# A change to a kernel

A Trainium2 kernel in raw Bass. Each change is traced through the code before it is run; then its result is given, and at the end why.

## The inputs

The reference program's inputs, by name, type and shape:

~~~text
x: float32 [1250, 512]
src: int32 [20000]
dst: int32 [20000]
edge_attr_4: float32 [20000, 4]
edge_attr_8: float32 [20000, 8]
L0_gnn_Wq: float32 [512, 512]
L0_gnn_Wk: float32 [512, 512]
L0_gnn_Wv: float32 [512, 512]
L0_gnn_Wo: float32 [512, 512]
L0_gnn_ln1_g: float32 [512]
L0_gnn_ln1_b: float32 [512]
L0_gnn_ln2_g: float32 [512]
L0_gnn_ln2_b: float32 [512]
L0_gnn_W1: float32 [512, 256]
L0_gnn_b1: float32 [256]
L0_gnn_W2: float32 [256, 512]
L0_gnn_b2: float32 [512]
L0_ffn_gate_w: float32 [8, 512]
L0_ffn_gate_b: float32 [8]
L0_ffn_w1: float32 [8, 512, 2048]
L0_ffn_b1: float32 [8, 2048]
L0_ffn_w2: float32 [8, 2048, 512]
L0_ffn_b2: float32 [8, 512]
L1_gnn_W_up0: float32 [128, 128]
L1_gnn_W_up1: float32 [128, 128]
L1_gnn_W_mlp1: float32 [8, 64]
L1_gnn_W_mlp2: float32 [64, 64]
L1_gnn_W_mlp3: float32 [64, 64]
L1_gnn_W_mlp4: float32 [64, 512]
L1_gnn_W_out0: float32 [256, 128]
L1_gnn_W_out1: float32 [256, 128]
L1_ffn_Wr_sp: float32 [512, 8]
L1_ffn_br_sp: float32 [8]
L1_ffn_Wr_fq: float32 [512, 8]
L1_ffn_br_fq: float32 [8]
L1_ffn_Ws1: float32 [512, 256]
L1_ffn_bs1: float32 [256]
L1_ffn_Ws2: float32 [256, 512]
L1_ffn_bs2: float32 [512]
L1_ffn_W1_sp: float32 [8, 512, 256]
L1_ffn_b1_sp: float32 [8, 256]
L1_ffn_W2_sp: float32 [8, 256, 512]
L1_ffn_b2_sp: float32 [8, 512]
L1_ffn_W1_fq: float32 [8, 512, 256]
L1_ffn_b1_fq: float32 [8, 256]
L1_ffn_W2_fq: float32 [8, 256, 512]
L1_ffn_b2_fq: float32 [8, 512]
~~~

## The kernel

This version passes the check below. Parts that the changes do not touch are left out, as marked.

~~~python
import math
from contextlib import ExitStack
import concourse.bass as bass
from concourse import mybir
F32 = mybir.dt.float32
F16 = mybir.dt.float16
F32R = mybir.dt.float32r
I32 = mybir.dt.int32
U32 = mybir.dt.uint32
ALU = mybir.AluOpType
ACT = mybir.ActivationFunctionType
X_AXIS = mybir.AxisListType.X
NODES, DIM, EDGES = 1250, 512, 20000
P = 125
TILES = NODES // P
KC = DIM // 128
HEADS, DK = 8, 64
LANES, EPP = 128, 1
HALFB, BLOCKS, REGIONS, REGION, CRING = 64, 2 * TILES, 4, 1024, 12
# ... lines 20 to 23 left out
BATCH = 16
# ... lines 25 to 34 left out
CHUNKS = [(0, 512), (512, 512), (1024, NODES - 1024)]
EXPERTS = 8
CAP0 = int(1.2 * NODES / EXPERTS)
ROWS0 = CAP0 + 1
SPLIT = 32
HALF0 = ROWS0 // 2
HALF0_PARTS = ((0, HALF0 // 16 * 16), (HALF0 // 16 * 16, HALF0))
TILE_PARTS = ((0, P // 8 * 8), (P // 8 * 8, P))
HID0 = 2048
MC0 = HID0 // 128
EXTRA = 8
WIDE_ROW = DIM + EXTRA
# ... lines 47 to 54 left out
        self.engine, self.done, self.n = engine, done, 0
# ... lines 56 to 59 left out
def gnn_moe_gnn_moe(nc, I, out):
# ... lines 61 to 65 left out
    def tile_in(stack):
        return lambda name, shape, dt=F32: stack.enter_context(nc.sbuf_tensor(fresh(name), shape, dt))
    def bank_in(stack):
        return lambda name, shape, dt=F32: stack.enter_context(nc.psum_tensor(fresh(name), shape, dt))
    finished = []
    def sems_in(stack):
        def allocate(*names):
            handles = [nc.alloc_semaphore(name=fresh(n)) for n in names]
            stack.callback(finished.extend, handles)
            return handles
        return allocate
# ... lines 77 to 82 left out
    def dram(name, shape, dt=F32):
        return nc.dram_tensor(name, shape, dt, kind="Internal").ap()
    rec_dram = dram("rec_dram", (SLOTS, REC))
# ... lines 86 to 93 stand in the diff
    with top:
        sb = tile_in(top)
        X128 = sb("X", [128, TILES, DIM])
        X = X128[0:P]
        FT = sb("FT", [128, KC, NODES])
        ident = sb("ident", [128, 128])
        ones = sb("ones", [128, 128])
        before = sb("before", [128, 128])
        earlier = sb("earlier", [128, 128])
# ... lines 103 to 107 left out
        def front(KT, V, turnI, spotI, endI):
            with ExitStack() as st:
# ... lines 110 to 116 left out
                stats_done, root_done, applied, turned, turned_moved = sems_in(st)(
                    "ln_stats", "ln_root", "ln_applied", "x_turned", "turned_moved")
                done, moved, upper_moved, v_moved = sems_in(st)(
# ... lines 120 to 131 left out
                base, grp = sb("base", [LANES, BLOCKS]), sb("grp", [LANES, BLOCKS])
# ... lines 133 to 146 left out
                stats, mv = sb("stats", [P, TILES, 6]), sb("mv", [P, TILES, 2])
# ... lines 148 to 152 left out
                jobs = [(which, j, c0, cn) for which in range(2) for j in range(KC) for c0, cn in CHUNKS]
# ... lines 154 to 159 left out
                with nc.Block() as block:
                    @block.sync
                    def _(sp):
# ... lines 163 to 176 left out
                        sp.dma_start(X[0:120], x_rows[0:120]).then_inc(x_in, 16)
                        sp.dma_start(X[120:P], x_rows[120:P]).then_inc(x_in, 16)
                        for i, name in enumerate(("L0_gnn_Wq", "L0_gnn_Wk", "L0_gnn_Wv")):
# ... lines 180 to 185 stand in the diff
                            zeros_in += fill_zeros(sp, target[NODES:NODES + 128, :], zeroed)
                        for j in range(KC):
                            sp.wait_ge(moved, (j + 1) * len(CHUNKS))
# ... lines 189 to 192 left out
                        sp.wait_ge(zeroed, zeros_in)
                    @block.gpsimd
                    def _(pool):
# ... lines 196 to 205 left out
                        nc.gpsimd.iota(numbers[:], pattern=[[1, GROUPS]], base=0, channel_multiplier=0,
                                       allow_small_or_imprecise_dtypes=True)
                        nc.gpsimd.iota(count[:], pattern=[[1, 128]], base=0, channel_multiplier=0,
                                       allow_small_or_imprecise_dtypes=True)
                        nc.gpsimd.iota(zeros[:, DIM + 4:WIDE_ROW], pattern=[[0, 4]], base=NODES, channel_multiplier=1,
                                       allow_small_or_imprecise_dtypes=True)
                        nc.gpsimd.memset(zeros[:, 0:DIM + 4], 0.0).then_inc(consts, 1)
                        pool.wait_ge(consts, 1)
                        nc.gpsimd.affine_select(out=before[:], in_=before[:], compare_op=ALU.is_ge, fill=1.0,
                                                base=0, pattern=[[-1, 128]], channel_multiplier=1)
                        nc.gpsimd.affine_select(out=ident[:], in_=ident[:], compare_op=ALU.not_equal, fill=1.0,
                                                base=0, pattern=[[-1, 128]], channel_multiplier=1)
                        nc.gpsimd.affine_select(out=earlier[:], in_=earlier[:], compare_op=ALU.is_ge, fill=1.0,
                                                base=0, pattern=[[1, 128]], channel_multiplier=-1).then_inc(consts, 1)
# ... lines 220 to 401 left out
                mv = sb("mv", [P, TILES, 2])
# ... lines 403 to 448 left out
        def turning(stack, src, dst, chunks, ready=None):
            chunks = chunks or [lambda t, k=k: src[:, t, 128 * k:128 * (k + 1)] for k in range(KC)]
            ps = bank_in(stack)("ps", [128, 4, 512])
            turned, moved = sems_in(stack)("turned", "moved")
# ... lines 453 to 622 left out
                S = sb("S", [P, 2, NODES])
# ... lines 624 to 685 left out
                        def step(r, par, h, earlier, after):
                            i = 2 * r + par
                            n = HEADS * i + h
                            if after >= 2:
                                pe.wait_ge(masked, n + 2)
                                ahead = (HEADS * par + h + 2) // HEADS
                                scores(ahead % 2, (h + 2) % HEADS, r + 1 + ahead // 2)
                            if earlier >= 2:
                                if h % 2 == 0:
                                    pe.wait_ge(copied, 2 * n)
                                if h == 2:
                                    pe.wait_ge(normed, i + 1)
                                values(par if h >= 2 else 1 - par, (h // 2 - 1) % PAIRS, h % 2)
                                if h == 1:
                                    spread_inverse(1 - par, i)
                            if after >= 1:
                                pe.wait_ge(copied, 2 * (n + 1))
                                pe.wait_ge(probs_ready, n + 2)
                                turn((h + 1) % HEADS)
# ... lines 705 to 747 left out
                        def step(r, par, h, earlier, after):
                            i = 2 * r + par
                            n = HEADS * i + h
                            if after >= 2:
                                dve.wait_ge(turned, 2 * (n + 1))
                                ahead = (HEADS * par + h + 2) // HEADS
                                mask(n + 2, ahead % 2, (h + 2) % HEADS, r + 1 + ahead // 2)
                            if h == 1 and earlier >= 2:
                                normalise(i - 1, 1 - par)
                            if after >= 1:
                                if earlier >= 3:
                                    dve.wait_ge(valued, pairs_before(r, par, h))
                                copy(n + 1, h + 1)
                            if h == 3 and i + 1 < TILES:
                                deepen(i + 1)
                            if h == HEADS - 1:
                                dve.wait_ge(probs_ready, n + 1)
                                nc.vector.reciprocal(rz[:], z[:, par, :]).then_inc(inverse, 1)
                                nc.vector.tensor_scalar(has[:], mx[:, par, h:h + 1], 1e20, None, ALU.is_lt).then_inc(inverse, 1)
                                dve.wait_ge(inverse, 3 * i + 2)
                                nc.vector.tensor_scalar(rz_wide[:], rz[:].unsqueeze(2).to_broadcast([P, HEADS, DK]),
                                                        has[:], None, ALU.mult).then_inc(inverse, 1)
# ... lines 770 to 792 left out
                        def step(r, par, h, earlier, after):
                            n = 2 * HEADS * r + HEADS * par + h
                            if h == 1 and earlier >= 2:
                                lift(2 * r + par - 1, 1 - par)
                            if after >= 2:
                                ahead = (HEADS * par + h + 2) // HEADS
                                exp(n + 2, ahead % 2, (h + 2) % HEADS)
                            if after >= 1:
                                if earlier >= 3:
                                    act.wait_ge(valued, pairs_before(r, par, h))
                                copy(n + 1, h + 1)
# ... lines 804 to 821 left out
                mixed, stats1, root1, steps, normed1 = sems_in(st)("mixed", "stats1", "root1", "steps", "normed1")
# ... lines 823 to 834 left out
                st6, mv = sb("st6", [P, 3, 6]), sb("mv", [P, 3, 2, 2])
# ... lines 836 to 1088 left out
        def edge_inputs(stack):
# ... lines 1090 to 1097 left out
            def load(sp):
# ... lines 1099 to 1108 left out
        def edge_layers(stack, inputs, banks):
# ... lines 1110 to 1113 left out
            stored = sems_in(stack)(*[f"hidden_stored{b}" for b in range(4)])
# ... lines 1115 to 1123 left out
            def on_pe(pe, step):
# ... lines 1125 to 1144 left out
            def on_act(act, step):
# ... lines 1146 to 1152 left out
                else:
                    if stage == 3 and batch >= 4:
                        act.wait_ge(stored[batch % 4], 16 * (batch // 4))
                    dst = (h1[:, x, 0:cols], h2[:, x, 0:cols], h3[:, batch % 4, 0:cols])[stage - 1]
                    nc.scalar.activation(dst, banks[x][:, 0:cols], ACT.Silu, scale=scales[stage - 1]).then_inc(out[x], 1)
            def store(sp, batch):
                cols = 64 * min(8, ETILES - 8 * batch)
                sp.wait_ge(out[batch % 2], 4 * (batch // 2) + 4)
                sp.dma_start(h3_dram[:, 512 * batch:512 * batch + cols], h3[:, batch % 4, 0:cols]).then_inc(stored[batch % 4], 16)
            def all_stored(sp):
# ... lines 1163 to 1169 stand in the diff
                    "place_steps", "nodes_numbered", "w8_ready", "turned", "first_out", "second_out", "compared", "ranked")
                upper_in, lower_in, unit_in, rows_in, owned, own_ready, bases_ready, slot_steps, sent = sems_in(st)(
                    "upper_in", "lower_in", "unit_in", "rows_in", "owned", "own_ready", "bases_ready", "slot_steps", "rows_sent")
                idxF = sb("idxF", [P, TILES, 2])
                oh = sb("oh", [P, 2, TILES, EXPERTS])
                w8, tmp, routed = (sb("w8", [P, TILES, EXPERTS]), sb("tmp", [P, TILES, EXPERTS]),
                                   sb("routed", [P, TILES, EXPERTS]))
# ... lines 1177 to 1187 stand in the diff
                ps = pb("ps", [128, 2, 2048])
                wide = [P, TILES, EXPERTS]
                OWN = 1280
                layer_pe, layer_act, store_hidden, all_stored = edge_layers(st, edges, [ps[:, x, 1536:2048] for x in range(2)])
                LAYERS = 8 * -(-ECHUNKS // 2)
                FIRST, SECOND = 8, 24
                with nc.Block() as block:
                    @block.sync
                    def _(sp):
# ... lines 1197 to 1203 stand in the diff
                        column = zeros[:SPLIT + EXPERTS, 0:1]
                        nc.gpsimd.tensor_copy(unit[:], column.to_broadcast([SPLIT + EXPERTS, EXPERTS]))
                        nc.gpsimd.tensor_copy(w8T[:], column.to_broadcast([SPLIT + EXPERTS, NODES])).then_inc(zeroed, 1)
# ... lines 1207 to 1213 stand in the diff
                            step(nc.gpsimd.tensor_tensor(mine, parts[:, t, :, 0], parts[:, t, :, 1], ALU.add))
                            step(nc.gpsimd.tensor_tensor(mine, mine, parts[:, t, :, 2], ALU.add))
                            step(nc.gpsimd.tensor_scalar(kept[:, t, :], mine, CAP0 - 0.5, None, ALU.is_lt))
                            step(nc.gpsimd.tensor_tensor(mine, mine, base[:, t, :], ALU.add))
# ... lines 1218 to 1220 left out
                            for c in range(2):
                                pool.indirect_dma_start(
                                    out=xin0, out_offset=bass.IndirectOffsetOnAxis(ap=slot_in[:, t, c:c + 1], axis=0),
                                    in_=N[:, t, :], in_offset=None).then_inc(sent, 16)
                        pool.wait_ge(sent, 16 * 2 * TILES)
# ... lines 1226 to 1232 stand in the diff
                        for c in range(2):
                            step(nc.vector.tensor_tensor(oh[:, c], e8, idxF[:, :, c:c + 1].to_broadcast(wide), ALU.is_equal))
                        step(nc.vector.tensor_tensor(routed[:], oh[:, 0], oh[:, 1], ALU.add))
                        step(nc.vector.tensor_scalar(routed[:], routed[:], -1.0, None, ALU.add))
                        step(nc.vector.tensor_tensor(w8[:], oh[:, 0], best[:, :, 0:1].to_broadcast(wide), ALU.mult))
# ... lines 1238 to 1240 left out
                        dve.sem_inc(w8_ready, 1)
                        dve.wait_ge(zeroed, 1)
                        for first in (0, SPLIT):
                            rows = slice(first, first + EXPERTS)
                            nc.vector.tensor_copy(unit[rows, :], ident[rows, rows]).then_inc(unit_in, 1)
                        dve.wait_ge(numbered, 1)
                        step(nc.vector.tensor_copy(nodeF[:], node[:]))
# ... lines 1248 to 1253 stand in the diff
                                                w8T[0:EXPERTS, :].bitcast(F32).rearrange("e (t n) -> e t n", n=P), ALU.subtract
                                                ).then_inc(lower_in, 1)
                        for c, copied in enumerate((first_out, second_out)):
# ... lines 1257 to 1263 left out
                        dve.sem_inc(own_ready, 1)
                        for n in range(2 * TILES):
# ... lines 1266 to 1269 left out
                            if t > 0:
                                nc.vector.tensor_scalar(junk[:, n % 2, 0:P * t], full[:, 0:P * t], mine, None, ALU.is_ge, ALU.add,
                                                        accum_out=parts[:, t, c, 0:1])
                            nc.vector.tensor_scalar(junk[:, n % 2, P * t:NODES], full[:, P * t:NODES], mine, None,
                                                    ALU.is_gt, ALU.add, accum_out=parts[:, t, c, 1:2])
# ... lines 1275 to 1287 stand in the diff
                            layer_pe(pe, step)
# ... lines 1289 to 1291 left out
                        for c in range(2):
# ... lines 1293 to 1296 left out
                            last.then_inc(turned, 1)
# ... lines 1298 to 1337 left out
        def fill_zeros(sp, target, zeroed):
            starts = range(0, target.shape[0], 128)
            for r in starts:
                m = min(128, target.shape[0] - r)
                sp.dma_start(target[r:r + m, :], zeros[:m, 0:target.shape[1]]).then_inc(zeroed, 16)
            return 16 * len(starts)
        def row_scatter(stack, src, slots, choices, target):
            (sent,) = sems_in(stack)("rows_sent")
            def program(pool):
                for t in range(TILES):
                    for c in range(choices):
                        pool.indirect_dma_start(
                            out=target, out_offset=bass.IndirectOffsetOnAxis(ap=slots[:, t, c:c + 1], axis=0),
                            in_=src[:, t, :], in_offset=None).then_inc(sent, 16)
                pool.wait_ge(sent, 16 * TILES * choices)
            return program
        def first_weights(stack):
            sb = tile_in(stack)
            W1, W2 = sb("W1_0", [128, KC, HID0]), sb("W2_0", [128, MC0, DIM])
            w1_loaded, w2_loaded, b_loaded = sems_in(stack)("w1_loaded0", "w2_loaded0", "b_loaded")
            b1raw, b2raw = sb("b1raw", [EXPERTS * MC0, 128]), sb("b2raw", [EXPERTS * KC, 128])
            def load(sp):
# ... lines 1360 to 1363 left out
            return (W1, W2, w1_loaded, w2_loaded, b1raw, b2raw, b_loaded), load
        def experts0(first):
            with ExitStack() as st:
                sb, pb = tile_in(st), bank_in(st)
# ... lines 1368 to 1384 stand in the diff
                hid = sb("hid", [128, MC0, ROWS0])
                hid_ps, y_ps, turn_ps = pb("hid_ps", [128, 4, 512]), pb("y_ps", [128, 2, 512]), pb("turn_ps", [128, 2, 512])
                with nc.Block() as block:
                    def load_rows(sp, e, b):
                        rows = xin0[bass.ds(e * ROWS0, ROWS0), :].rearrange("(c p) d -> p c d", p=HALF0)
                        for p0, p1 in HALF0_PARTS:
                            sp.dma_start(xe[b][p0:p1], rows[p0:p1]).then_inc(x_loaded[b], 16)
# ... lines 1392 to 1398 left out
                    def _(sp):
# ... lines 1400 to 1403 left out
                        with sp.Fori(0, EXPERTS // 2 - 1) as r:
# ... lines 1405 to 1435 stand in the diff
                        nc.tensor.transpose(y_ps[:, 0, 0:EXPERTS * MC0], b1raw[:], ident[:])
                        nc.tensor.transpose(y_ps[:, 1, 0:EXPERTS * KC], b2raw[:], ident[:EXPERTS * KC, :EXPERTS * KC]
                                            ).then_inc(b_turned, 1)
                        pe.wait_ge(b_ready, 2)
                        pe.sem_inc(back_moved, 2)
                        def turn(r, b):
                            e = 2 * r + b
                            pe.wait_ge(x_loaded[b], 32 * (r + 1))
                            for c in range(2):
                                if not (isinstance(r, int) and e == 0):
                                    pe.wait_ge(back_moved, 2 * (e - 1) + c + 1)
# ... lines 1447 to 1450 left out
                        def back(e, x_tiles):
                            pe.wait_ge(y_moved, KC * (e + 1))
# ... lines 1453 to 1494 left out
                    def _(act):
                        act.wait_ge(b_turned, 1)
                        nc.scalar.activation(b1T[:], y_ps[:, 0, 0:EXPERTS * MC0], ACT.Copy).then_inc(b_ready, 1)
                        nc.scalar.activation(b2T[:], y_ps[:, 1, 0:EXPERTS * KC], ACT.Copy).then_inc(b_ready, 1)
# ... lines 1499 to 1505 left out
                        def hidden(e):
                            for m in range(MC0):
                                act.wait_ge(hid_done, MC0 * e + m + 1)
                                nc.scalar.activation(hid[:, m, :], hid_ps[:, m % 4, 0:ROWS0], ACT.Gelu,
                                                     bias=b1T[:, bass.ds(e * MC0 + m, 1)]).then_inc(hid_moved, 1)
                        rows_in(0)
                        with act.Fori(0, EXPERTS - 1) as e:
                            hidden(e)
                            rows_in(e + 1)
# ... lines 1515 to 1565 stand in the diff
                def turn(t):
                    pe.wait_ge(normed, t + 1)
                    if t >= 1:
                        pe.wait_ge(moved, t)
# ... lines 1570 to 1572 left out
                    last.then_inc(turned, 1)
                def mix(t):
                    pe.wait_ge(moved, t + 1)
                    if t >= 2:
                        pe.wait_ge(rows_out, t - 1)
# ... lines 1578 to 1580 left out
                    last.then_inc(mixed, 1)
                pe.wait_ge(wup_in, 32)
# ... lines 1583 to 1587 left out
            def on_act(act):
# ... lines 1589 to 1603 left out
                def lift(t):
                    act.wait_ge(mixed, t + 1)
                    nc.scalar.activation(out_rows[:, t, :], up_ps[t % 2][:P, :], ACT.Copy, scale=1.0 / math.sqrt(MUL)).then_inc(rows_out, 1)
# ... lines 1607 to 1616 left out
            def on_dve(dve, between):
                step = Chain(dve, steps)
                def scale(t):
                    dve.wait_ge(root_done, t + 1)
# ... lines 1621 to 1644 stand in the diff
            LOOPS = (len(SIZES) - 1) // 2
            OHY, SUMS, LAG = 4, 4, 2
            with ExitStack() as st:
# ... lines 1648 to 1651 left out
                arrived = sems_in(st)(*[f"rows_arrived{t}" for t in range(BATCH)])
                h3_in = sems_in(st)("hidden_in0", "hidden_in1")
                (w_loaded, w_scaled, cleared, local, weighed, products, summed, taken, idx_ready, numbered, one_hots, weighted,
                 tick) = sems_in(st)(
# ... lines 1656 to 1661 left out
                idx = sb("idx", [128, 2, BATCH], I32)
                rows = sb("rows", [128, BATCH, DIM])
                lane = sb("lane", [128, HALFB])
                oh, ohy = sb("oh", [128, 2, BATCH, HALFB]), sb("ohy", [128, OHY, 4, HALFB])
# ... lines 1666 to 1672 stand in the diff
                        for par in range(2):
                            body(2 * r + par, par, BATCH)
# ... lines 1675 to 1679 left out
                    return SIZES[g + 1] if g + 1 < len(SIZES) else 0
                with nc.Block() as block:
# ... lines 1682 to 1688 stand in the diff
                        for c in range(ECHUNKS):
                            if c == 2:
                                store_rows(sp)
# ... lines 1692 to 1695 left out
                    @block.gpsimd
                    def _(pool):
# ... lines 1698 to 1704 stand in the diff
                            nc.gpsimd.tensor_copy(idx[:, par, 0:tiles], srcI[:, bass.ds(BATCH * g, tiles)]).then_inc(idx_ready, 1)
                            pool.wait_ge(idx_ready, g + 2)
                            pool.sem_inc(tick, 1)
                            for t in range(tiles):
                                pool.wait_ge(products, BATCH * g + t + 1)
                                pool.sem_inc(tick, 1)
                                pool.indirect_dma_start(
                                    out=rows[:, t, :], out_offset=None, in_=up_dram,
                                    in_offset=bass.IndirectOffsetOnAxis(ap=idx[:, par, t:t + 1], axis=0)
                                ).then_inc(arrived[t], 16)
                        rounds(pool, gather)
                    @block.tensor
                    def _(pe):
# ... lines 1718 to 1726 left out
                        def sum_tile(t):
                            first, last_of = t % EPP == 0, t % EPP == EPP - 1
# ... lines 1729 to 1795 left out
                        def between(t):
                            if t < 2:
                                first = CLEARED_BY_DVE + 2 * t
                                nc.vector.memset(MSG[:, first:first + 2, :], 0.0).then_inc(cleared, 1)
                            elif t == LATE:
                                dve.wait_ge(recs_loaded, 16)
                                nc.vector.tensor_copy(srcI[:], RECS[:, :, 0]).then_inc(idx_ready, 1)
                                nc.vector.memset(local_dst[:, GROUPS:, :], -1.0)
                                nc.vector.tensor_tensor(local_dst[:, 0:GROUPS], RECS[:, :, 1].rearrange("p (g t) -> p g t", t=EPP),
                                                        low[:].unsqueeze(2).to_broadcast([128, GROUPS, EPP]), ALU.subtract
                                                        ).then_inc(local, 1)
                            elif t == LATE + 1:
                                dve.wait_ge(w_loaded, 32)
                                nc.vector.tensor_scalar(W4[:], W4[:], SILU_2MOM / math.sqrt(EHID), None, ALU.mult).then_inc(w_scaled, 1)
                                dve.wait_ge(w_scaled, 1)
                                nc.vector.tensor_scalar(W4[:, 384:512], W4[:, 384:512], 1 / math.sqrt(3), None, ALU.mult
                                                        ).then_inc(w_scaled, 1)
                            elif t == LATE + 2:
                                dve.wait_ge(numbered, 1)
                                dve.wait_ge(local, 1)
                                mark(0, 0, BATCH)
# ... lines 1817 to 1861 left out
                st6, mv = sb("st6", [P, TILES, 6]), sb("mv", [P, TILES, 2])
# ... lines 1863 to 2148 left out
        def bank_weights(stack, bank, up=None):
# ... lines 2150 to 2160 left out
        def tile_biases(stack, expertI):
            RING = 5
# ... lines 2163 to 2180 left out
        def experts1(expertI, first, space, N_rows, slots_of_second, biases, shared_stored, result):
            KEPT, FETCHED = 4, 5
            RING, (b1_in, b1B, load_b1), (b2_in, b2B, load_b2) = biases
            FC = FF1 // 128
            N = 2 * TT1
            with ExitStack() as st:
# ... lines 2187 to 2211 left out
                with nc.Block() as block:
# ... lines 2213 to 2249 left out
                        def fetch(n):
                            pool.wait_ge(ids_in, n + 1)
                            if n == 0:
                                pool.wait_ge(shared_stored, 32 * TILES)
                            if n == TT1:
                                for u in range(FETCHED):
                                    pool.wait_ge(sent_on[u], 16 * len(range(u, TT1, FETCHED)))
                            if n >= FETCHED:
                                pool.wait_ge(sent_on[n % FETCHED], 16 * (n // FETCHED))
                            pool.indirect_dma_start(
                                out=got[n % FETCHED], out_offset=None, in_=(x_shared, x_first)[n // TT1],
                                in_offset=bass.IndirectOffsetOnAxis(ap=nodeI[:, n:n + 1], axis=0)).then_inc(arrived[n % FETCHED], 16)
# ... lines 2262 to 2329 left out
                    def _(act):
                        def x_back(n):
# ... lines 2332 to 2350 left out
                    def _(dve):
                        def weigh(n):
# ... lines 2353 to 2355 left out
                            rows = got[n % FETCHED]
                            nc.vector.scalar_tensor_tensor(out=rows, in0=ye[n % KEPT], scalar=gate[:, n:n + 1], in1=rows,
                                                           op0=ALU.mult, op1=ALU.add).then_inc(weighed, 1)
                        for s in range(N + 4):
# ... lines 2360 to 2370 left out
                            if 2 <= s < N + 2:
# ... lines 2372 to 2376 left out
                                nc.vector.tensor_tensor(ye[n % KEPT], y_ps[:, n % 2, :], b2B[n % RING][:], ALU.add
                                                        ).then_inc(y_moved, 1)
# ... lines 2379 to 2382 left out
        with ExitStack() as attention:
            sb1 = tile_in(attention)
# ... lines 2385 to 2388 left out
            LA = sb1("LA", [P, TILES, NODES])
            QS, tiles_scored, q_split, stage, split = query_tiles(attention)
            count_edges(LA, stage, split, turnI, spotI, endI)
            attend(KT, V, LA, FT, QS, tiles_scored, q_split, stage, split)
# ... lines 2393 to 2412 stand in the diff
                top_of, slots = sb2("top_of", [P, 2 * TILES]), sb2("slots", [128, 2 * TILES], I32)
                expertI = sb2("expertI", [P, 2 * TT1], I32)
                biases, load_first_biases = tile_biases(ffn, expertI)
                space = MSG[:].rearrange("p b n -> p (b n)")
                N = space[:P, 0:TILES * WIDE_ROW].rearrange("p (t n) -> p t n", n=WIDE_ROW)
# ... lines 2418 to 2441 left out
~~~

## The check

Each version is built for the chip and then run in the instruction-level simulator with its race detector on. The run must end, and the outputs must be finite and agree with the reference within bounds. A version can fail by a data race, a semaphore race, a deadlock, NaN or inf, wrong values, a read of memory that it has not written, or a refusal by the build. The simulator fills memory that was never written with NaN and refuses most reads of bytes that still belong to an earlier tile.

## Change 1, to the kernel above

~~~diff
--- before.py
+++ after.py
@@ -86,8 +86,8 @@
     h3_dram = dram("h3_dram", (128, 512 * ECHUNKS))
     q_dram = dram("q_dram", (DK, HEADS, NODES))
     up_dram = dram("up_dram", (NODES, DIM))
-    xin0 = dram("xin0", (EXPERTS * ROWS0 + 2 * NODES, DIM))
-    yout0 = dram("yout0", (EXPERTS * ROWS0, DIM))
+    xin0 = dram("xin0", (EXPERTS * ROWS0 + 2 * NODES, WIDE_ROW))
+    x_dense = dram("x_dense", (NODES + 128, DIM))
     xin1 = {b: dram("xin1_" + b, (ROWS1, WIDE_ROW)) for b in BANKS}
     x_shared = dram("x_shared", (NODES + 128, DIM))
     x_first = dram("x_first", (NODES + 128, DIM))
@@ -180,6 +180,7 @@
                             sp.dma_start(W[i][:], I[name].rearrange("(k p) n -> p k n", p=128)).then_inc(w_in[i], 16)
                         sp.wait_ge(consts, 1)
                         zeros_in = fill_zeros(sp, xin0, zeroed)
+                        zeros_in += fill_zeros(sp, x_dense[NODES:NODES + 128, :], zeroed)
                         for bank in BANKS:
                             zeros_in += fill_zeros(sp, xin1[bank], zeroed)
                         for target in (x_shared, x_first):
@@ -1163,7 +1164,7 @@
                 for b in range(4):
                     sp.wait_ge(stored[b], 16 * len(range(b, ECHUNKS, 4)))
             return on_pe, on_act, store, all_stored
-        def place_choices(N, best, bestI, weight, slot_in, slot_out, sync_work, edges):
+        def place_choices(N, best, bestI, slot_in, sync_work, edges):
             with ExitStack() as st:
                 sb, pb = tile_in(st), bank_in(st)
                 steps, numbered, w8_ready, turned, first_out, second_out, compared, ranked = sems_in(st)(
@@ -1177,11 +1178,10 @@
                 w8T = sb("w8T", [SPLIT + EXPERTS, NODES], F32R)
                 ohT = sb("ohT", [SPLIT + EXPERTS, 2, NODES], F32R)
                 unit = sb("unit", [SPLIT + EXPERTS, EXPERTS], F32R)
-                (zeroed,) = sems_in(st)("zeroed")
+                zeroed, tagged, x_stored = sems_in(st)("zeroed", "rows_tagged", "x_stored")
                 junk, same = sb("junk", [P, 2, NODES]), sb("same", [P, 2, P])
                 own = sb("own", [P, TILES, 2])
                 parts = sb("parts", [P, TILES, 2, 3])
-                rank, keep = sb("rank", [P, TILES, 2]), sb("keep", [P, TILES, 2])
                 base, node, nodeF = (sb("base", [P, TILES, 2]), sb("node", [P, TILES, 2], I32),
                                      sb("nodeF", [P, TILES, 2]))
                 place, kept = sb("place", [P, TILES, 2]), sb("kept", [P, TILES, 2])
@@ -1197,7 +1197,11 @@
                         sync_work(sp)
                         for b in range(ECHUNKS):
                             store_hidden(sp, b)
+                            if b < TILES:
+                                for p0, p1 in TILE_PARTS:
+                                    sp.dma_start(x_dense[P * b + p0:P * b + p1, :], X[p0:p1, b, :]).then_inc(x_stored, 16)
                         all_stored(sp)
+                        sp.wait_ge(x_stored, 32 * TILES)
                     @block.gpsimd
                     def _(pool):
                         step = Chain(pool, slot_steps)
@@ -1207,7 +1211,10 @@
                         nc.gpsimd.tensor_copy(ohT[:], column.unsqueeze(2).to_broadcast([SPLIT + EXPERTS, 2, NODES])).then_inc(zeroed, 1)
                         nc.gpsimd.iota(node[:], pattern=[[P, TILES], [NODES, 2]], base=EXPERTS * ROWS0,
                                        channel_multiplier=1).then_inc(numbered, 1)
+                        nc.gpsimd.iota(N[:, :, DIM + 4:WIDE_ROW], pattern=[[P, TILES], [0, 4]], base=0, channel_multiplier=1,
+                                       allow_small_or_imprecise_dtypes=True).then_inc(tagged, 1)
                         pool.wait_ge(bases_ready, 1)
+                        pool.wait_ge(tagged, 3)
                         for t in range(TILES):
                             pool.wait_ge(ranked, 2 * (t + 1))
                             mine = place[:, t, :]
@@ -1226,7 +1233,6 @@
                     @block.vector
                     def _(dve):
                         step = Chain(dve, steps)
-                        nc.vector.memset(slot_out[:], 0)
                         step(nc.vector.memset(parts[:], 0.0))
                         step(nc.vector.tensor_copy(idxF[:], bestI[:, :, 0:2]))
                         e8 = count[:P, 0:EXPERTS].unsqueeze(1).to_broadcast(wide)
@@ -1248,6 +1254,8 @@
                         step(nc.vector.scalar_tensor_tensor(out=base[:], in0=idxF[:], scalar=float(ROWS0), in1=nodeF[:],
                                                             op0=ALU.mult, op1=ALU.subtract))
                         dve.sem_inc(bases_ready, 1)
+                        nc.vector.tensor_copy(N[:, :, DIM:DIM + 2], best[:, :, 0:2]).then_inc(tagged, 1)
+                        nc.vector.tensor_copy(N[:, :, DIM + 2:DIM + 4], idxF[:]).then_inc(tagged, 1)
                         dve.wait_ge(upper_in, 1)
                         nc.vector.tensor_tensor(w8T[SPLIT:SPLIT + EXPERTS, :].rearrange("e (t n) -> e t n", n=P),
                                                 ps[:EXPERTS, 0, 0:128 * TILES].rearrange("e (t n) -> e t n", n=128)[:, :, 0:P],
@@ -1275,13 +1283,6 @@
                             nc.vector.scalar_tensor_tensor(out=same[:, n % 2, :], in0=full[:, P * t:P * (t + 1)], scalar=mine,
                                                            in1=earlier[:P, :P], op0=ALU.is_equal, op1=ALU.mult,
                                                            accum_out=parts[:, t, c, 2:3]).then_inc(ranked, 1)
-                        dve.wait_ge(ranked, 2 * TILES)
-                        step(nc.vector.tensor_reduce(rank[:], parts[:], X_AXIS, ALU.add))
-                        step(nc.vector.tensor_scalar(keep[:], rank[:], CAP0 - 0.5, None, ALU.is_lt))
-                        step(nc.vector.scalar_tensor_tensor(out=rank[:], in0=idxF[:], scalar=float(ROWS0), in1=rank[:],
-                                                            op0=ALU.mult, op1=ALU.add))
-                        step(nc.vector.tensor_tensor(slot_out[:P], rank[:], keep[:], ALU.mult))
-                        step(nc.vector.tensor_tensor(weight[:], best[:, :, 0:2], keep[:], ALU.mult))
                     @block.tensor
                     def _(pe):
                         for step in range(0, FIRST):
@@ -1368,17 +1369,18 @@
                 x_loaded = sems_in(st)("x_loaded0", "x_loaded1")
                 w1_loaded = [first[2], *sems_in(st)("w1_loaded1")]
                 w2_loaded = [first[3], *sems_in(st)("w2_loaded1")]
-                stored = sems_in(st)("stored0", "stored1")
-                (last_stored,) = sems_in(st)("last_stored")
+                landed = sems_in(st)("rows_landed0", "rows_landed1")
                 (b_turned, b_ready, x_turned, x_moved, hid_done, hid_moved, y_done, y_moved, back_done,
-                 back_moved, y_free, tick) = sems_in(st)(
+                 back_moved, matched, noted, tick) = sems_in(st)(
                     "b_turned", "b_ready", "x_turned", "x_moved", "hid_done", "hid_moved", "y_done",
-                    "y_moved", "back_done", "back_moved", "y_free", "tick")
+                    "y_moved", "back_done", "back_moved", "choices_matched", "rows_noted", "tick")
                 W1 = [first[0], sb("W1_1", [128, KC, HID0])]
                 W2 = [first[1], sb("W2_1", [128, MC0, DIM])]
                 b1raw, b2raw, b_loaded = first[4:]
                 b1T, b2T = sb("b1T", [128, EXPERTS * MC0]), sb("b2T", [128, EXPERTS * KC])
-                xe = [sb(f"xe{i}", [HALF0, 2, DIM]) for i in range(2)]
+                xe = [sb(f"xe{i}", [HALF0, 2, WIDE_ROW]) for i in range(2)]
+                match, weight = sb("match", [HALF0, 2, EXPERTS, 2]), sb("weight", [HALF0, EXPERTS, 2])
+                nodeI = sb("nodeI", [HALF0, EXPERTS, 2], I32)
                 ye = [sb(f"ye{i}", [HALF0, 2, DIM]) for i in range(2)]
                 flat = FT[:].rearrange("p k n -> p (k n)")
                 xT, yT = (flat[:, KC * ROWS0 * i:KC * ROWS0 * (i + 1)].rearrange("p (k n) -> p k n", k=KC) for i in range(2))
@@ -1405,31 +1407,26 @@
                             for b in range(2):
                                 sp.wait_ge(hid_done, MC0 * (2 * r + b + 1))
                                 sp.sem_inc(tick, 1)
+                                sp.wait_ge(noted, 2 * (2 * r + b + 1))
+                                sp.sem_inc(tick, 1)
                                 load_rows(sp, 2 * r + 2 + b, b)
                                 load_first(sp, 2 * r + 2 + b, b)
                                 sp.wait_ge(y_done, KC * (2 * r + b + 1))
                                 sp.sem_inc(tick, 1)
                                 load_second(sp, 2 * r + 2 + b, b)
-                        last = EXPERTS - 1
-                        for c in range(2):
-                            sp.wait_ge(back_moved, 2 * last + c + 3)
-                            first = last * ROWS0 + HALF0 * c
-                            for p0, p1 in HALF0_PARTS:
-                                sp.dma_start(yout0[first + p0:first + p1, :], ye[last % 2][p0:p1, c, :]).then_inc(last_stored, 16)
-                        sp.wait_ge(last_stored, 64)
                     @block.gpsimd
                     def _(pool):
-                        def store(r, b):
-                            pool.wait_ge(back_moved, 2 * (2 * r + b + 1) + 2)
-                            pool.sem_inc(tick, 1)
-                            rows = yout0[bass.ds((2 * r + b) * ROWS0, ROWS0), :].rearrange("(c p) d -> p c d", p=HALF0)
-                            pool.dma_start(rows, ye[b][:]).then_inc(stored[b], 16)
-                            pool.wait_ge(stored[b], 16 * (r + 1))
-                            pool.sem_inc(y_free, 1)
-                        with pool.Fori(0, EXPERTS // 2 - 1) as r:
-                            for b in range(2):
-                                store(r, b)
-                        store(EXPERTS // 2 - 1, 0)
+                        for e in range(EXPERTS):
+                            b = e % 2
+                            pool.wait_ge(noted, 2 * (e + 1))
+                            if e >= 1:
+                                pool.wait_ge(landed[1 - b], 32 * ((e - 1) // 2 + 1))
+                            for c in range(2):
+                                pool.wait_ge(back_moved, 2 * e + c + 3)
+                                pool.indirect_dma_start(
+                                    out=x_dense, out_offset=bass.IndirectOffsetOnAxis(ap=nodeI[:, e, c:c + 1], axis=0),
+                                    in_=ye[b][:, c, :], in_offset=None, compute_op=ALU.add).then_inc(landed[b], 16)
+                        pool.wait_ge(landed[(EXPERTS - 1) % 2], 32 * (EXPERTS // 2))
                     @block.tensor
                     def _(pe):
                         pe.wait_ge(b_loaded, 32)
@@ -1515,51 +1512,53 @@
                         hidden(EXPERTS - 1)
                     @block.vector
                     def _(dve):
-                        dve.sem_inc(y_free, 2)
                         dve.wait_ge(b_ready, 2)
-                        with dve.Fori(0, EXPERTS // 2) as r:
-                            for b in range(2):
-                                e = 2 * r + b
-                                for d in range(KC):
-                                    dve.wait_ge(y_done, KC * e + d + 1)
-                                    nc.vector.tensor_scalar(yT[:, d, :], y_ps[:, d % 2, 0:ROWS0], b2T[:, bass.ds(e * KC + d, 1)],
-                                                            None, ALU.add).then_inc(y_moved, 1)
-                                dve.wait_ge(y_free, e + 1)
-                                for c in range(2):
-                                    dve.wait_ge(back_done, 2 * e + c + 1)
-                                    nc.vector.tensor_copy(ye[b][:, c, :], turn_ps[:HALF0, c, :]).then_inc(back_moved, 1)
-        def send_rows(stack, picks, turn_ps, up_ps):
-            RING = 8
+                        for e in range(EXPERTS):
+                            r, b = divmod(e, 2)
+                            dve.wait_ge(x_loaded[b], 32 * (r + 1))
+                            nc.vector.tensor_copy(nodeI[:, e, :], xe[b][:, :, DIM + 4]).then_inc(noted, 1)
+                            for c in range(2):
+                                nc.vector.scalar_tensor_tensor(out=match[:, c, e, :], in0=xe[b][:, :, DIM + 2 + c], scalar=float(e),
+                                                               in1=xe[b][:, :, DIM + c], op0=ALU.is_equal, op1=ALU.mult
+                                                               ).then_inc(matched, 1)
+                            dve.wait_ge(matched, 2 * (e + 1))
+                            nc.vector.tensor_tensor(weight[:, e, :], match[:, 0, e, :], match[:, 1, e, :], ALU.add).then_inc(noted, 1)
+                            for d in range(KC):
+                                dve.wait_ge(y_done, KC * e + d + 1)
+                                nc.vector.tensor_scalar(yT[:, d, :], y_ps[:, d % 2, 0:ROWS0], b2T[:, e * KC + d:e * KC + d + 1],
+                                                        None, ALU.add).then_inc(y_moved, 1)
+                            dve.wait_ge(noted, 2 * (e + 1))
+                            if e >= 2:
+                                dve.wait_ge(landed[b], 32 * r)
+                            for c in range(2):
+                                dve.wait_ge(back_done, 2 * e + c + 1)
+                                nc.vector.tensor_scalar(ye[b][:, c, :], turn_ps[:HALF0, c, :], weight[:, e, c:c + 1], None, ALU.mult
+                                                        ).then_inc(back_moved, 1)
+        def send_rows(stack, turn_ps, up_ps):
             sb = tile_in(stack)
-            arrived = sems_in(stack)(*[f"expert_rows{i}" for i in range(RING)])
-            (wup_in, added, stats_done, root_done, steps, scaled, normed, turned, moved, mixed, rows_out, stored) = sems_in(stack)(
-                "wup_in", "added", "ln_stats", "ln_root", "ln_steps", "ln_scaled", "normed", "turned", "turned_moved",
+            x_back = sems_in(stack)(*[f"x_back{t}" for t in range(TILES)])
+            (wup_in, stats_done, root_done, steps, scaled, normed, turned, moved, mixed, rows_out, stored) = sems_in(stack)(
+                "wup_in", "ln_stats", "ln_root", "ln_steps", "ln_scaled", "normed", "turned", "turned_moved",
                 "mixed", "rows_out", "rows_stored")
             W = sb("Wup", [128, 2, MUL])
-            got = sb("got", [128, RING, DIM])
             st6, mv = sb("st6", [P, TILES, 6]), sb("mv", [P, TILES, 2])
             root, rstd, shift = sb("root", [P, TILES]), sb("rstd", [P, TILES]), sb("shift", [P, TILES])
             N, NT = sb("Nup", [P, 2, DIM]), sb("NTup", [128, 2, 4, P])
             out_rows = sb("out_rows", [P, TILES, DIM])
-            jobs = [(t, *pick) for t in range(TILES) for pick in picks]
-            per_tile = len(picks)
             def load(sp):
+                for t in range(TILES):
+                    if t == 2:
+                        load_mixer(sp)
+                    for p0, p1 in TILE_PARTS:
+                        sp.dma_start(X[p0:p1, t, :], x_dense[P * t + p0:P * t + p1, :]).then_inc(x_back[t], 16)
+            def load_mixer(sp):
                 sp.dma_start(W[:, 0, :], I["L1_gnn_W_up0"]).then_inc(wup_in, 16)
                 sp.dma_start(W[:, 1, :], I["L1_gnn_W_up1"]).then_inc(wup_in, 16)
-            def first_added(sp):
-                sp.wait_ge(added, per_tile)
             def store(sp):
                 for t in range(TILES):
                     sp.wait_ge(rows_out, t + 1)
                     for p0, p1 in TILE_PARTS:
                         sp.dma_start(up_dram[P * t + p0:P * t + p1, :], out_rows[p0:p1, t, :]).then_inc(stored, 16)
-            def fetch(pool):
-                for n, (t, source, slots, _) in enumerate(jobs):
-                    if n >= RING:
-                        pool.wait_ge(added, n - RING + 1)
-                    pool.indirect_dma_start(
-                        out=got[:, n % RING, :], out_offset=None, in_=source,
-                        in_offset=bass.IndirectOffsetOnAxis(ap=slots(t), axis=0)).then_inc(arrived[n % RING], 16)
             def all_stored(engine):
                 engine.wait_ge(stored, 32 * TILES)
             def on_pe(pe):
@@ -1621,24 +1620,18 @@
                     step(nc.vector.reciprocal(rstd[:, t:t + 1], root[:, t:t + 1]))
                     nc.vector.scalar_tensor_tensor(out=shift[:, t:t + 1], in0=mv[:, t, 0:1], scalar=-1.0,
                                                    in1=rstd[:, t:t + 1], op0=ALU.mult, op1=ALU.mult).then_inc(scaled, 1)
-                for n, (t, _, _, weight) in enumerate(jobs):
-                    dve.wait_ge(arrived[n % RING], 16 * (n // RING + 1))
-                    if n >= 1:
-                        dve.wait_ge(added, n)
-                    nc.vector.scalar_tensor_tensor(out=X[:, t, :], in0=got[:P, n % RING, :], scalar=weight(t),
-                                                   in1=X[:, t, :], op0=ALU.mult, op1=ALU.add).then_inc(added, 1)
-                    if n % per_tile == 0 and t >= 1:
+                for t in range(TILES):
+                    dve.wait_ge(x_back[t], 32)
+                    step(nc.vector.bn_stats(st6[:, t, :], X[:, t, :]))
+                    nc.vector.bn_aggr(mv[:, t, :], st6[:, t, :]).then_inc(stats_done, 1)
+                    if t >= 1:
                         scale(t - 1)
-                    if n % per_tile == per_tile - 1:
-                        dve.wait_ge(added, n + 1)
-                        step(nc.vector.bn_stats(st6[:, t, :], X[:, t, :]))
-                        nc.vector.bn_aggr(mv[:, t, :], st6[:, t, :]).then_inc(stats_done, 1)
-                        between(t)
+                    between(t)
                 scale(TILES - 1)
             def all_out(engine):
                 engine.wait_ge(rows_out, TILES)
-            return load, first_added, store, fetch, all_stored, on_pe, on_act, on_dve, all_out
-        def messages(MSG, picks):
+            return load, store, all_stored, on_pe, on_act, on_dve, all_out
+        def messages(MSG):
             BATCH = 8
             FULL, REST = ETILES // BATCH, ETILES % BATCH
             SIZES = [BATCH] * FULL + [REST] * (REST > 0)
@@ -1666,7 +1659,7 @@
                 prod = sb("prod", [128, SUMS, 8, MUL])
                 blocks_of = sb("blocks_of", [128, GROUPS + LAG], I32)
                 acc, w_ps = pb("acc", [128, SUMS, 512]), pb("w_ps", [128, 4, 512])
-                load_mix, first_added, store_rows, fetch_rows, rows_stored, mix_on_pe, mix_on_act, mix_on_dve, mixed_out = send_rows(st, picks, w_ps[:, 2, :], (w_ps[:, 1, :], w_ps[:, 3, :]))
+                load_mix, store_rows, rows_stored, mix_on_pe, mix_on_act, mix_on_dve, mixed_out = send_rows(st, w_ps[:, 2, :], (w_ps[:, 1, :], w_ps[:, 3, :]))
                 CLEARED_BY_DVE, LATE = 4, 4
                 def rounds(engine, body):
                     with engine.Fori(0, LOOPS) as r:
@@ -1682,7 +1675,6 @@
                     @block.sync
                     def _(sp):
                         load_mix(sp)
-                        first_added(sp)
                         sp.dma_start(RECS[:], rec_dram.rearrange("(p c) w -> p c w", p=128)).then_inc(recs_loaded, 16)
                         for half in range(2):
                             sp.dma_start(W4[EHID * half:EHID * (half + 1), :], I["L1_gnn_W_mlp4"]).then_inc(w_loaded, 16)
@@ -1698,7 +1690,6 @@
                         nc.gpsimd.iota(lane[:], pattern=[[1, HALFB]], base=0, channel_multiplier=0,
                                        allow_small_or_imprecise_dtypes=True).then_inc(numbered, 1)
                         pool.sem_inc(products, BATCH)
-                        fetch_rows(pool)
                         pool.wait_ge(idx_ready, 1)
                         rows_stored(pool)
                         def gather(g, par, tiles):
@@ -2393,20 +2384,19 @@
         with ExitStack() as moe:
             sb1 = tile_in(moe)
             best, bestI = sb1("best", [P, TILES, 8]), sb1("bestI", [P, TILES, 8], U32)
-            weight = sb1("weight", [P, TILES, 2])
-            slot_in, slot_out = sb1("slot_in", [P, TILES, 2], I32), sb1("slot_out", [128, TILES, 2], I32)
+            slot_in = sb1("slot_in", [P, TILES, 2], I32)
             with ExitStack() as first:
                 weights_of_first, load_first_weights = first_weights(first)
                 with ExitStack() as routing:
                     sb2 = tile_in(routing)
-                    N, probs = sb2("N", [P, TILES, DIM]), sb2("probs", [P, TILES, EXPERTS])
+                    N, probs = sb2("N", [P, TILES, WIDE_ROW]), sb2("probs", [P, TILES, EXPERTS])
                     edges, load_edges, clear_edges = edge_inputs(routing)
-                    dense(N, probs, best, bestI, load_edges, clear_edges)
-                    place_choices(N, best, bestI, weight, slot_in, slot_out, load_first_weights, edges)
+                    dense(N[:, :, 0:DIM], probs, best, bestI, load_edges, clear_edges)
+                    place_choices(N, best, bestI, slot_in, load_first_weights, edges)
                 experts0(weights_of_first)
             recycle()
             MSG = sb1("MSG", [128, BLOCKS, DIM])
-            messages(MSG, [(yout0, lambda t, c=c: slot_out[:, t, c:c + 1], lambda t, c=c: weight[:, t, c:c + 1]) for c in range(2)])
+            messages(MSG)
             with ExitStack() as ffn:
                 sb2 = tile_in(ffn)
                 first_bank, load_first_bank = bank_weights(ffn, BANKS[0])
~~~

### Trace

1. Hunks in order.
- DRAM: `xin0` rows widen to `WIDE_ROW` = 520; `yout0` goes; `x_dense` (1378 × 512) arrives.
- front: zero fill of `x_dense[1250:1378]` on `zeroed`.
- `place_choices`: drops `rank`, `keep`, `slot_out`, `weight`; adds `tagged`, `x_stored`; SP stores `X` to `x_dense`; Pool iota and two VectorE copies fill `N[:, :, 512:520]`.
- `experts0`: `landed`, `matched`, `noted` replace `stored`, `last_stored`, `y_free`; `xe` widens; new `match`, `weight`, `nodeI`; Pool scatter-adds `ye` into `x_dense`; the VectorE loop is unrolled.
- `send_rows`, `messages`: gathers go; `X` is reloaded on `x_back[t]`; `first_added` goes.
- caller: `N` widens; `dense` gets `N[:, :, 0:DIM]`.

2. Constants. CAP0 = int(187.5) = 187, ROWS0 = 188, HALF0 = 94, HALF0_PARTS (0,80),(80,94), TILE_PARTS (0,120),(120,125). `xin0` has 1504 + 2500 = 4004 rows.

3. Fill of `xin0`. `fill_zeros` copies `zeros[:m, 0:520]`. Columns 0:516 hold 0; columns 516:520 hold `NODES` + partition, by the iota with `base=NODES, channel_multiplier=1`. An unfilled row r thus names node 1250 + (r mod 128), at most 1377, inside `x_dense`, in rows now zero-filled. `zeros_in +=` keeps the final `sp.wait_ge(zeroed, zeros_in)` complete.

4. Tags on `N`. The iota writes p + 125t, the node number, into 516:520 (+1); the copies write `best` into 512:514 and `idxF` into 514:516 (+2). `pool.wait_ge(tagged, 3)` needs all three and precedes the scatter of `N[:, t, :]`, 520 wide on both sides. `idxF` comes from a `step(...)` of the chain, whose body is left out; its read follows several later steps. All 520 columns have a writer.

5. Removed ranking block. `dve.wait_ge(ranked, 2 * TILES)` leaves with it; Pool still waits `ranked` to 2(t+1) = 20 at t = 9. `slot_in` is formed on Pool from `parts`, untouched.

6. Store of `X`. The stores sit under `if b < TILES` inside `range(ECHUNKS)`; the wait is 32 × 10 = 320. ECHUNKS is left out. `h3_dram` has 512 × ECHUNKS columns and `store` takes 64 columns a tile, 8 tiles a batch; 20000 edges at two per column already give 20 batches. So b reaches 9: 20 DMAs, 320, one total wait. The stores only read `X`.

7. `noted` increments. Per expert the copy to `nodeI` gives +1 and the `weight` add +1. The add follows `dve.wait_ge(matched, 2(e+1))`; both come from one in-order queue, and every wait is on an even value 2(e+1). At that value `nodeI[:, e]` and `weight[:, e]` are written and all VectorE reads of `xe[b]` are over. SP: r=0, b=0 waits 2, then loads expert 2 into `xe[0]`; r=2, b=1 waits 12, loads expert 7. `x_loaded[b]` cannot pass 32(r+1) early, since the next load needs `noted`, which follows VectorE's own wait. The added `sem_inc(tick, 1)` doubles a separator; no wait on `tick` is printed.

8. Weights. `match[:, c, e, :]` = (choice c == e) × gate c over both halves; `weight[:, e, h]` sums the choices; `weight[:, e, c:c+1]` with c as half matches `ye[b][:, c, :]`. Unfilled rows have gate 0, so weight 0 even at e = 0 where choice 0.0 matches; their inputs are zeros and outputs finite. Operands start at partition 0; the `ye` op has one PSUM tensor and an fp32 SBUF pointer scalar, read after `dve.wait_ge(noted, 2(e+1))`. The old code also sent dropped choices to weight 0; now they sit beyond row 1504 and are never loaded.

9. `back_moved`. PE presets 2. VectorE's write for (e, c) brings 2 + 2e + c + 1, the Pool wait `2 * e + c + 3`: e=0 gives 3, 4; e=7 gives 17, 18. `ye` reads are ordered.

10. `landed`. Each expert adds 32 to `landed[b]`. Pool at e=1 waits `landed[0]` ≥ 32, e=2 `landed[1]` ≥ 32, e=3 `landed[0]` ≥ 64, e=7 `landed[0]` ≥ 128; finally `landed[1]` ≥ 128. VectorE at e=2 waits `landed[0]` ≥ 32 before overwriting `ye[0]`, at e=7 `landed[1]` ≥ 96. Could later increments meet these? Expert e's DMAs need `back_moved` from VectorE after its wait, and Pool's wait concerns a semaphore whose next DMAs Pool issues later. Experts are therefore serialised, and no cycle forms: `landed` for e−2 needs no VectorE work later than e−2.

11. The two scatter-adds of one expert. c=0 and c=1 are issued with only `back_moved` between them, both with `out=x_dense`. Do they touch the same bytes? The Trainium skill, DMA: Bandwidth & Descriptors, warns that an accumulating DMA loses writes landing on the same bytes meanwhile, and that indices repeated inside one DMA keep one addend. Real nodes: the two top choices differ, so a node occurs once per expert. Spare rows: half c covers rows 188e + 94c + p, p < 94. Within a half, 94 consecutive rows give distinct values mod 128. Across halves, rows p and 94 + p' coincide when 94 + p' − p = 128, so p' = p + 34, p ≤ 59, with both rows unfilled. Rows fill by rank from 0, so a row p ≤ 59 is unfilled only when the expert holds under 60 choices; the mean is 2500 / 8 ≈ 312 against capacity 187. Short of a starved expert, the only spare rows are at the tail, the halves are disjoint, and nothing overlaps in bytes. Whether the check treats the whole `x_dense` as the footprint, the Trainium skill does not say; the passing scatters into `xin0` share one `out` unordered, but that does not settle the accumulate form.

12. Legality. Accumulate is issued from GpSimd, as that page requires; fp32 both sides, int32 indices from exact floats ≤ 1377. The compute op on an indirect scatter is the form the page describes.

13. Space in `experts0`. W1, W2 pairs take 4 × 32 KiB; growth is 2 × 64 B in `xe`, 128 B `match`, 64 + 64 B; `weight` and `slot_out` leave. `send_rows` loses 16 KiB of `got`. `N` grows 320 B. The total cannot be formed.

14. Reload in `messages`. `x_dense` is final at Pool's last `landed` wait in the earlier block. Each `x_back[t]` receives 32 and `dve.wait_ge(x_back[t], 32)` precedes `bn_stats`. ScalarE's reads of `X` (lines left out) follow `scaled`, which comes after that wait. Per tile the order is stats, `scale(t-1)`, `between(t)`; `root_done` for t−1 needs `stats_done` ≥ t, already given. `wup_in` still reaches 32 through `load_mixer` at t = 2. `first_added` only delayed loads that carry their own semaphores. `dense` with a sliced `N` is left out; rows of 512 stay contiguous.

15. Weighing. No certain fault appears. The possible ones, in order: the unordered pair of scatter-adds in step 11, disjoint by data; a builder objection in unseen `dense` or to the accumulate. The riskiest new access is the scatter-add into `x_dense`, closed across experts by `pool.wait_ge(landed[1 - b], 32 * ((e - 1) // 2 + 1))` and within an expert by distinct node numbers. The version should pass.

Verdict before the run: it passes the check (chance of passing: 66 in 100).

### Result

The version failed with a data race.

~~~text
RaceCondition: Single-core race (core 0)
READ(x_dense) without proper synchronization with prior op WRITE(x_dense) that updates rows_landed0 to 16, but this READ only waited on rows_landed0 >= 0. Both are SDMA packets (numbered per (queue, engine) ring, over the whole run, in the order their producers registered them): prior is packet #177 on SWDGE queue 0 (qPoolDynamic) engine 4; current is packet #178 on SWDGE queue 0 (qPoolDynamic) engine 7: different SDMA engines of one queue, and nothing but a waited semaphore orders packets across engines. Remedy: wait the earlier DMA's semaphore before issuing the later one, or keep every pack [cut]
Prior Instruction I-9615 :  PL DMACopy out=[dt.float32@x_dense_set:[[512, 1378], [1, 512]]] in=[dt.float32@ye0_set:[[1024, 94], [1, 512]], dt.int32@nodeI_set:[[16, 94], [1, 1]], R[Pool_last_index_9613]] queue=qPoolDynamic mode=Copy oob_is_err=True cce_op=AluOpType.add single_packet=False ant_dge_precooked=False  update:S[rows_landed0]+=16
Current Instruction I-9619 :  PL DMACopy out=[dt.float32@x_dense_set:[[512, 1378], [1, 512]]] in=[dt.float32@ye0_set+512:[[1024, 94], [1, 512]], dt.int32@nodeI_set+1:[[16, 94], [1, 1]], R[Pool_last_index_9617]] queue=qPoolDynamic mode=Copy oob_is_err=True cce_op=AluOpType.add single_packet=False ant_dge_precooked=False  update:S[rows_landed0]+=16
~~~

## Trying a fix

Step 11 names the pair: I-9615 (c=0, packet #177, engine 4) and I-9619 (c=1, packet #178, engine 7) accumulate into x_dense, the latter having waited only rows_landed0 >= 0. Its closure by distinct nodes failed the check. Pool must wait for landed[b] between the halves; the cut message's remedy agrees.

~~~diff
--- before.py
+++ after.py
@@ -1424,4 +1424,6 @@
                             for c in range(2):
                                 pool.wait_ge(back_moved, 2 * e + c + 3)
+                                if c == 1:
+                                    pool.wait_ge(landed[b], 32 * (e // 2) + 16)
                                 pool.indirect_dma_start(
                                     out=x_dense, out_offset=bass.IndirectOffsetOnAxis(ap=nodeI[:, e, c:c + 1], axis=0),
~~~

Expert e starts with landed[b] at 32 * (e // 2); its first half adds 16, so the new wait is met exactly and orders the second half. The existing waits order neighbouring experts. VectorE needs nothing from the second half before the waited increment, so no cycle forms. No memory is added. The main risk is a fault in the wider rows or the reload that this race hid. Chance of passing: 83 in 100.

The patched version passed the check.

The run confirms that `pool.wait_ge(landed[b], 32 * (e // 2) + 16)` removes the reported race and that no further fault shows in the check; the patched version was not run on a chip. The patch cures the unordered pair. It gives up the overlap of one expert's two scatter-adds. The pass does not settle whether both named one spare row. No other accumulating DMA is printed.

## Why change 1 failed

The deciding rule stands in the message and in the Trainium skill, DMA: Bandwidth & Descriptors: an accumulating DMA beside another access of the same bytes must wait for the earlier DMA's semaphore, because it reads its destination and writes it later. `pool.wait_ge(back_moved, 2 * e + c + 3)` orders VectorE's write of `ye`, not the first DMA.

The message does not name the row. Either both DMAs name one spare row among 1250 to 1377, which by step 11's arithmetic needs expert 0 to hold under 60 choices, or the checker counts all of `x_dense` as touched; the printed lines do not settle which (not run).

Before the change each half of an expert was stored in its own rows of `yout0` without a compute op, and VectorE formed the sums, held in order by `dve.wait_ge(added, n)`.

A real node occurs once per expert and spare rows receive weight 0 and are never reloaded, so the code shows no harm to outputs on a chip. If both DMAs do name one spare row, the race on that row's bytes is real, but no later line reloads them; the patch orders the pair without changing an output that the kernel uses.

The trace in hindsight. Step 11 saw the unordered pair and cited the right rule, then closed it on data: "Short of a starved expert, the only spare rows are at the tail, the halves are disjoint". Its arithmetic holds, but the even load was assumed from a mean of 312, and nothing printed bounds what the router gives expert 0. It also left the footprint question open. Step 15 repeated the closure "within an expert by distinct node numbers", which leaves out the spare rows, and forecast a pass. The unordered scatters into `xin0` in the passing kernel carry no compute op, and dropped choices get rows of their own from the `node` iota; spare indices here repeat every 128 rows. Step 10's ordering holds between experts but does not reach the two halves of one.

To carry over. When a change issues an accumulating DMA into bytes that another DMA in flight may also touch, check that the later one waits on the earlier one's full completion count, inside an inner loop too. Disjointness that rests on an assumed routing balance, with padding rows sharing indices, does not close the question.
